# A change to a kernel

A Trainium2 kernel in raw Bass. Each change is traced through the code before it is run; then its result is given, and at the end why.

## The inputs

From the reference program:

~~~python
kernel_name = 'mk_flamingo_gated_d2_seqx_r8_0dd4af'
~~~

The reference program's inputs, by name, type and shape:

~~~text
x: float32 [16, 128, 128]
ctx_1024: float32 [16, 128, 128]
g_xattn: float32 [2]
g_ffn: float32 [2]
L0_xattn_Wk_w: float32 [128, 128]
L0_xattn_Wk_b: float32 [128]
L0_xattn_Wq_w: float32 [128, 128]
L0_xattn_Wq_b: float32 [128]
L0_xattn_Wv_w: float32 [128, 128]
L0_xattn_Wv_b: float32 [128]
L0_xattn_Wo_w: float32 [128, 128]
L0_xattn_Wo_b: float32 [128]
L0_ffn_gate_kernel: float32 [128, 8]
L0_ffn_w0_kernel: float32 [8, 128, 256]
L0_ffn_w1_kernel: float32 [8, 128, 256]
L0_ffn_wo_kernel: float32 [8, 256, 128]
L1_xattn_w_cq: float32 [128]
L1_xattn_b_cq: float32 []
L1_xattn_w_c: float32 [128]
L1_xattn_b_c: float32 []
L1_xattn_w_q: float32 [128]
L1_xattn_b_q: float32 []
L1_xattn_W_l: float32 [128, 512]
L1_xattn_b_l: float32 [128]
L1_ffn_w_gate: float32 [512, 128]
L1_ffn_w_up: float32 [512, 128]
L1_ffn_w_down: float32 [128, 512]
~~~

## The kernel

This version passes the check below. Parts that the changes do not touch are left out, as marked.

~~~python
from contextlib import ExitStack
import concourse.bass as bass
from concourse import mybir
ALU = mybir.AluOpType
ACT = mybir.ActivationFunctionType
AX = mybir.AxisListType
F32 = mybir.dt.float32
F32R = mybir.dt.float32r
BF16 = mybir.dt.bfloat16
U32 = mybir.dt.uint32
P = 128
BATCH = 16
PAIRS = BATCH // 2
TOK = 2 * P
HEADS = 16
DH = P // HEADS
HALF = P // 2
EXPERTS = 8
HID = 256
TILES = EXPERTS * HID // P
TPE = HID // P
INNER = 512
NI = INNER // P
EPS = 1e-5
ROUND = 1.5 * 2.0 ** 23
VSTEP = P + DH
SLOTS = 128
AT = {
    "sp.load_a": 0, "sp.store_parts": (56, 72), "sp.fetch_rows": (80, 80), "sp.load_res": 128, "sp.load_f": 384,
    "sp.store": 632,
    "pool.ct_lo": 0, "pool.a_rstd": 0, "pool.part3": (32, 48), "pool.head_sum": (104, 136, 168, 200),
    "pool.head_norm": (112, 144, 176, 208), "pool.x_res": 136, "pool.m_rstd": 240, "pool.top_probs": 280,
    "pool.f_rstd": 416, "pool.y_res": 416, "pool.f_prod": 488, "pool.g_rstd": 512,
    "act.ct_hi": 0, "act.a_xhi": 16, "act.part1": (24, 40), "act.part2": (33, 49),
    "act.head_exp": (104, 136, 168, 200), "act.o_t": (200, 224), "act.m_xhi": 256,
    "act.m_tanh": (264, 272, 280, 288, 296, 304, 312, 320, 328, 336, 344, 352, 360, 368, 376, 384),
    "act.top_exp": 272, "act.f_ct": 432, "act.f_exp": 448, "act.f_an": 456, "act.f_at": 464,
    "act.f_exp_max": 472, "act.f_c2q": 480, "act.g_qt": 528, "act.g_tanh": (536, 552, 568, 584),
    "act.g_pr": (592, 608), "act.g_pq": (596, 612), "act.g_pt": (600, 616),
    "pe.a_xt": 16, "pe.kq": (24, 40), "pe.scores": (96, 128, 160, 192), "pe.v": 120,
    "pe.weighted_v": (200, 200, 224, 224), "pe.out": (208, 232), "pe.m_xt": 256, "pe.gate": 264,
    "pe.up": (264, 272, 280, 288, 296, 304, 312, 320, 328, 336, 344, 352, 360, 368, 376, 384),
    "pe.down": (288, 304, 320, 336, 352, 368, 384, 400), "pe.f_ct": 432, "pe.f_scores": 440, "pe.f_at": 464,
    "pe.f_c2q": 480, "pe.f_z": 496, "pe.g_qt": 528, "pe.g_up": (536, 552, 568, 584), "pe.g_pt": (600, 616),
    "pe.g_down": (608, 624),
    "dve.a_stats": 0, "dve.a_norm": 8, "dve.a_xlo": 16, "dve.part_rest": (24, 40),
    "dve.head_max": (96, 128, 160, 192), "dve.head_shift": (97, 129, 161, 193),
    "dve.head_inv": (111, 143, 175, 207), "dve.v_diag": 120, "dve.x1": (216, 240), "dve.m_stats": 240,
    "dve.m_norm": 248, "dve.m_xlo": 256, "dve.logits": 264, "dve.top2": 264,
    "dve.m_u": (272, 280, 288, 296, 304, 312, 320, 328, 336, 344, 352, 360, 368, 376, 384, 392),
    "dve.m_h": (273, 281, 289, 297, 305, 313, 321, 329, 337, 345, 353, 361, 369, 377, 385, 393),
    "dve.weights": 284, "dve.y": (296, 312, 328, 344, 360, 376, 392, 408), "dve.f_stats": 416,
    "dve.f_norm": 424, "dve.f_max": 440, "dve.f_ainv": 456, "dve.f_max_max": 464, "dve.f_w14": 488,
    "dve.x3": 504, "dve.g_quant": 512, "dve.g_u": (544, 560, 576, 592), "dve.g_p": (545, 561, 577, 593),
    "dve.g_pquant": (562, 594), "dve.out": (616, 632),
}
LAST = max(max(v) if isinstance(v, tuple) else v for v in AT.values())
TURNS = PAIRS + LAST // SLOTS
LOOP_FROM, LOOP_TO = LAST // SLOTS + 1, PAIRS
class Pair:
    def __init__(self, i, c):
        self.i, self.c = i, c
        self.first = isinstance(i, int) and c == 0
    def count(self, per_pair, k):
        return self.i * per_pair + (self.c * per_pair + k)
    def before(self, n=1):
        return Pair(self.i, self.c - n)
    def rows(self):
        return slice(self.c, self.c + 1) if isinstance(self.i, int) else bass.ds(self.i + self.c, 1)
    def after(self):
        return Pair(self.i, self.c + 1) if not isinstance(self.i, int) or self.c + 1 < PAIRS else None
def due(turn, j, step, n=None):
    offset = AT[step] if n is None else AT[step][n]
    if (j - offset) % SLOTS:
        return None
    p = Pair(turn.i, turn.c - (offset - j) // SLOTS)
    return p if not isinstance(turn.i, int) or 0 <= p.c < PAIRS else None
def wait(eng, sem, value):
    if not isinstance(value, int) or value > 0:
        eng.wait_ge(sem, value)
def turns(eng, body):
    for t in range(LOOP_FROM):
        body(Pair(0, t))
    with eng.Fori(0, LOOP_TO - LOOP_FROM) as i:
        body(Pair(i, LOOP_FROM))
    for t in range(LOOP_TO, TURNS):
        body(Pair(0, t))
def build(nc, A, out):
    ctx = ExitStack()
    with ctx:
        def sb(name, shape, dt=F32):
            return ctx.enter_context(nc.sbuf_tensor(name, shape, dt))
        def bank(name, shape=(P, 512)):
            return ctx.enter_context(nc.psum_tensor(name, list(shape), F32))
        def sem(name):
            return ctx.enter_context(nc.semaphore(name))
# ... lines 97 to 126 left out
        ident = sb("ident", [P, P])
# ... lines 128 to 135 left out
        x_res = sb("x_res", [P, 2, P])
# ... lines 137 to 144 left out
        a_xlo = sb("a_xlo", [P, TOK], F32R)
        qk_parts = sb("qk_parts", [P, 2, 3, TOK], BF16)
        qk_rest = sb("qk_rest", [P, 2, TOK])
        k_rows = sb("k_rows", [P, HEADS // 2, TOK], BF16)
        q_rows = sb("q_rows", [P, HEADS // 2, TOK], BF16)
        v_diag = sb("v_diag", [P, 2, HEADS * VSTEP])
        head_max = sb("head_max", [P, 2, HALF])
        shifted = sb("shifted", [P, 2, HEADS, HALF])
        attn = sb("attn", [P, 2, HEADS, P])
        tree = sb("tree", [P, 15, HALF])
        head_inv = sb("head_inv", [P, HALF])
        o_t = sb("o_t", [P, 2, P])
        x1 = sb("x1", [P, 2, P])
        m_st = sb("m_st", [P, 2, 6])
        m_mv = sb("m_mv", [P, 2, 2])
        m_rs = sb("m_rs", [P, 2, 2])
        m_xn = sb("m_xn", [P, 2, P])
        m_xhi = sb("m_xhi", [P, TOK], F32R)
        m_xlo = sb("m_xlo", [P, TOK], F32R)
        logits = sb("logits", [P, 2, EXPERTS])
# ... lines 165 to 173 left out
        weights = sb("weights", [P, 2, EXPERTS])
        m_tanh = sb("m_tanh", [P, 2, TOK])
        m_u = sb("m_u", [P, 2, TOK])
        m_h = sb("m_h", [P, 4, TOK])
# ... lines 178 to 184 left out
        f_ct = sb("f_ct", [P, TOK])
# ... lines 186 to 190 left out
        f_ainv = sb("f_ainv", [P, 2])
        f_an = sb("f_an", [P, 2, P])
        f_at = sb("f_at", [P, TOK])
# ... lines 194 to 199 left out
        f_prod = sb("f_prod", [P, TOK])
        f_q2c = sb("f_q2c", [P, 2])
        f_w14 = sb("f_w14", [P, 2, P])
        y_res = sb("y_res", [P, 2, P])
# ... lines 204 to 228 left out
        ps_d = bank("ps_d")
        ps_a = bank("ps_a")
        ps_f = bank("ps_f")
        ps_g = bank("ps_g")
        parts_dram = nc.dram_tensor("parts_dram", (2, PAIRS, P, 3, TOK), BF16, kind="Internal").ap()
# ... lines 234 to 236 left out
        rows_in = [sem("k_rows_in"), sem("q_rows_in")]
# ... lines 238 to 280 left out
        def _(sp):
            def body(t):
                for j in range(SLOTS):
                    if p := due(t, j, "sp.load_a"):
# ... lines 285 to 288 left out
                        sp.sem_inc(s_sp_passed, 1)
                        sp.dma_start(x_in[:], x_d[p.rows()].rearrange("o s b d -> s (o b) d")).then_inc(ld_a, 16)
                        sp.dma_start(ct_in[:].rearrange("d (b s) -> d b s", b=2),
                                     ct_d[p.rows()].rearrange("o d b s -> d (o b) s")).then_inc(ld_a, 16)
                    for n in range(2):
                        if p := due(t, j, "sp.store_parts", n):
# ... lines 295 to 298 left out
                    for n, rows in enumerate((k_rows, q_rows)):
                        if p := due(t, j, "sp.fetch_rows", n):
                            sp.wait_ge(parts_out[n], p.count(16, 16))
                            sp.sem_inc(s_sp_passed, 1)
                            wait(sp, s_score, p.before().count(4, 4))
                            sp.sem_inc(s_sp_passed, 1)
                            at = 0
                            for a, reps in enumerate((3, 2, 1)):
                                for hq in range(2):
                                    lo = hq * HALF + at * DH
                                    for b in range(reps):
                                        part = a if n == 0 else b
                                        src = parts_dram[n][p.rows(), hq * HALF:(hq + 1) * HALF, part, :]
                                        sp.dma_start(rows[lo + b * DH:lo + (b + 1) * DH, :, :],
                                                     src.rearrange("o (j h) t -> (o j) h t", h=HEADS // 2)
                                                     ).then_inc(rows_in[n], 16)
                                at += reps
                    if p := due(t, j, "sp.load_res"):
                        wait(sp, s_x1, p.before().count(2, 2))
                        sp.sem_inc(s_sp_passed, 1)
                        sp.dma_start(x_res[:], x_d[p.rows()].rearrange("o s b d -> s (o b) d")).then_inc(ld_res, 16)
                    if p := due(t, j, "sp.load_f"):
                        wait(sp, s_fq, p.before().count(1, 1))
                        sp.sem_inc(s_sp_passed, 1)
                        sp.dma_start(ctx_in[:], c_d[p.rows()].rearrange("o s b d -> s (o b) d")).then_inc(ld_f, 16)
                        sp.dma_start(ctf_in[:].rearrange("d (b s) -> d b s", b=2),
                                     ct_d[p.rows()].rearrange("o d b s -> d (o b) s")).then_inc(ld_f, 16)
                    if p := due(t, j, "sp.store"):
                        sp.wait_ge(s_o, p.count(2, 2))
                        sp.sem_inc(s_sp_passed, 1)
                        sp.dma_start(o_d[p.rows()].rearrange("o s b d -> s (o b) d"), o_sb[:]).then_inc(stored, 16)
            turns(sp, body)
            sp.wait_ge(stored, 16 * PAIRS)
        @block.gpsimd
        def _(pool):
            pool.memset(ident[:], 0.0).then_inc(c_id, 1)
            pool.wait_ge(c_id, 1)
            pool.affine_select(out=ident[:], in_=ident[:], compare_op=ALU.not_equal, fill=1.0, base=0,
# ... lines 337 to 344 left out
            pool.wait_ge(c_id, 2)
            pool.tensor_copy(ident_bf[:], ident[:]).then_inc(c_misc, 1)
            pool.memset(v_diag[:], 0.0).then_inc(c_zero, 1)
            pool.wait_ge(c_misc, 7)
            def rstd(p, s_mv, s_rs, mv, rs, readers):
                pool.wait_ge(s_mv, p.count(2, 2))
                wait(pool, readers, p.before().count(2, 2))
                pool.tensor_tensor(rs[:, 0, :], mv[:, :, 1], eps_col[:], ALU.add).then_inc(s_rs, 1)
                pool.wait_ge(s_rs, p.count(2, 1))
                pool.tensor_tensor(rs[:, 1, :], rs[:, 0, :], minus_half[:], ALU.pow).then_inc(s_rs, 1)
            def body(t):
                for j in range(SLOTS):
# ... lines 357 to 369 left out
                    if p := due(t, j, "pool.top_probs"):
                        pool.wait_ge(s_texp, p.count(1, 1))
                        wait(pool, s_w12, p.before().count(4, 4))
                        pool.wait_ge(c_thh, 1)
                        pool.tensor_tensor(tsum[:], texp[:], ones[:, 0:2].unsqueeze(2), ALU.add).then_inc(s_tp, 1)
                        pool.tensor_tensor(texp[:], texp[:], th_half[:].unsqueeze(1).to_broadcast([P, 2, 1]),
                                           ALU.mult).then_inc(s_tp, 1)
# ... lines 377 to 385 left out
                    if p := due(t, j, "pool.y_res"):
                        wait(pool, s_x3, p.before().count(1, 1))
                        pool.wait_ge(s_y, p.count(2 * EXPERTS, 2 * EXPERTS))
                        pool.wait_ge(c_thbo, 2)
                        pool.tensor_tensor(y_res[:], y[:], bl_all[:].unsqueeze(1).to_broadcast([P, 2, P]),
# ... lines 391 to 393 left out
                    if p := due(t, j, "pool.f_prod"):
                        pool.wait_ge(s_fc2, p.count(1, 1))
                        wait(pool, s_fz, p.before().count(1, 1))
                        pool.tensor_tensor(f_prod[:], f_ct[:], f_c2q[:], ALU.mult).then_inc(s_fpr, 1)
                    if p := due(t, j, "pool.x_res"):
                        pool.wait_ge(ld_res, p.count(16, 16))
                        pool.wait_ge(c_thbo, 1)
                        pool.tensor_tensor(x_res[:], x_res[:], bo_all[:].unsqueeze(1).to_broadcast([P, 2, P]),
                                           ALU.add).then_inc(s_xb, 1)
                    for u in range(4):
                        b, k0 = u // 2, HALF * (u % 2)
                        e = attn[:, b, :, k0:k0 + HALF]
                        if p := due(t, j, "pool.head_sum", u):
                            pool.wait_ge(s_exp, p.count(4, u + 1))
                            wait(pool, s_hinv, p.count(4, u))
                            src, at, n = e, 0, HEADS // 2
                            lvl = 0
                            while n:
                                lvl += 1
                                dst = tree[:, at:at + n, :]
                                pool.tensor_tensor(dst, src[:, 0:n, :], src[:, n:2 * n, :], ALU.add).then_inc(s_tree, 1)
                                if n > 1:
                                    pool.wait_ge(s_tree, p.count(16, 4 * u + lvl))
                                src, at, n = dst, at + n, n // 2
                        if p := due(t, j, "pool.head_norm", u):
                            pool.wait_ge(s_hinv, p.count(4, u + 1))
                            pool.tensor_tensor(e, e, head_inv[:].unsqueeze(1).to_broadcast([P, HEADS, HALF]),
                                               ALU.mult).then_inc(s_attn, 1)
            turns(pool, body)
        @block.scalar
        def _(act):
            act.preload_act_table(ACT.Exp)
            for src, dst in (("wq", wqkv_raw[:, 0]), ("wk", wqkv_raw[:, 1]), ("wv", wqkv_raw[:, 2]),
                             ("bq", bqk[:, 0:1]), ("bk", bqk[:, 1:2])):
                act.dma_start(dst, A[src]).then_inc(w_attn, 16)
            act.dma_start(bv_all[:], A["bv"].partition_broadcast(P)).then_inc(w_attn, 16)
            act.dma_start(wo_t[:], A["wo"]).then_inc(w_attn, 16)
# ... lines 431 to 439 left out
            for i, src in enumerate(("w_cq", "w_q", "w_c")):
                act.dma_start(wcq[:, i:i + 1], A[src]).then_inc(w_fin, 16)
            for i, src in enumerate(("b_cq", "b_q", "b_c")):
                act.dma_start(bsum3[:, i:i + 1], A[src].partition_broadcast(P)).then_inc(w_fin, 16)
            act.dma_start(wl[:], A["wl"].rearrange("(k d) o -> d k o", d=P)).then_inc(w_fin, 16)
            act.dma_start(bl_all[:], A["bl"].partition_broadcast(P)).then_inc(w_fin, 16)
# ... lines 446 to 451 left out
            act.wait_ge(c_wq, 1)
            act.activation(wqkv_hi[:], wqkv_raw[:], ACT.Copy).then_inc(c_hi, 1)
            def body(t):
                for j in range(SLOTS):
                    if p := due(t, j, "act.ct_hi"):
                        act.wait_ge(ld_a, p.count(32, 32))
                        wait(act, s_v, p.before().count(1, 1))
                        act.activation(ct_hi[:], ct_in[:], ACT.Copy).then_inc(s_cthi, 1)
                    if p := due(t, j, "act.a_xhi"):
                        act.wait_ge(s_axt, p.count(1, 1))
                        act.activation(a_xhi[:], ps_a[:, 0:TOK], ACT.Copy).then_inc(s_axhi, 1)
                    for n in range(2):
                        if p := due(t, j, "act.part1", n):
# ... lines 465 to 468 left out
                        if p := due(t, j, "act.part2", n):
                            act.wait_ge(s_rest[n], p.count(1, 1))
                            act.activation(qk_parts[:, n, 1], qk_rest[:, n], ACT.Copy).then_inc(s_p2[n], 1)
                    for k in range(TILES):
                        if p := due(t, j, "act.m_tanh", k):
                            act.wait_ge(s_z, p.count(TILES, k + 1))
                            wait(act, s_mu, p.count(TILES, k - 1))
                            act.activation(m_tanh[:, k % 2], ps_z[k % 2][:, 0:TOK], ACT.Tanh,
                                           scale=0.5).then_inc(s_mt, 1)
                    if p := due(t, j, "act.m_xhi"):
                        act.wait_ge(s_mxt, p.count(1, 1))
                        wait(act, s_z, p.before().count(TILES, TILES))
                        act.activation(m_xhi[:], ps_a[:, 0:TOK], ACT.Copy).then_inc(s_mxhi, 1)
                    for u in range(4):
                        if p := due(t, j, "act.head_exp", u):
                            b, k0 = u // 2, HALF * (u % 2)
                            act.wait_ge(s_shift, p.count(4, u + 1))
                            wait(act, s_pv, p.before().count(2, b + 1))
                            act.activation(attn[:, b, :, k0:k0 + HALF], shifted[:, u % 2], ACT.Exp).then_inc(s_exp, 1)
                    for b in range(2):
                        if p := due(t, j, "act.o_t", b):
                            act.wait_ge(s_pv, p.count(2, b + 1))
                            wait(act, s_res, p.before().count(2, b + 1))
                            act.activation(o_t[:, b], ps_a[:, 0:P], ACT.Copy).then_inc(s_ot, 1)
                    if p := due(t, j, "act.top_exp"):
                        act.wait_ge(s_tdf, p.count(1, 1))
                        wait(act, s_tp, p.before().count(5, 5))
                        act.activation(texp[:], tdiff[:], ACT.Exp).then_inc(s_texp, 1)
                    if p := due(t, j, "act.f_ct"):
                        act.wait_ge(s_fct, p.count(1, 1))
                        wait(act, s_fz, p.before().count(1, 1))
                        act.activation(f_ct[:], ps_f[:, 0:TOK], ACT.Copy).then_inc(s_fcs, 1)
                        wait(act, s_fs, p.before().count(1, 1))
                        act.activation(f_ctq[:], ps_f[:, 0:TOK], ACT.Identity, scale=wcq[:, 0:1],
# ... lines 503 to 509 left out
                    if p := due(t, j, "act.f_an"):
                        act.wait_ge(s_fai, p.count(1, 1))
                        wait(act, s_fat, p.before().count(1, 1))
                        for b in range(2):
                            act.activation(f_an[:, b], f_a[:, b], ACT.Identity,
                                           scale=f_ainv[:, b:b + 1]).then_inc(s_fan, 1)
                    if p := due(t, j, "act.f_at"):
                        act.wait_ge(s_fat, p.count(1, 1))
                        wait(act, s_fq, p.before().count(1, 1))
                        act.activation(f_at[:], ps_f[:, 0:TOK], ACT.Copy).then_inc(s_fats, 1)
                    if p := due(t, j, "act.f_exp_max"):
                        act.wait_ge(s_fnmm, p.count(1, 1))
# ... lines 522 to 530 left out
                    if p := due(t, j, "act.f_c2q"):
                        act.wait_ge(s_fq, p.count(1, 1))
                        wait(act, s_fz, p.before().count(1, 1))
                        wait(act, s_fpr, p.before().count(1, 1))
                        act.activation(f_c2q[:], ps_f[:, 0:TOK], ACT.Copy).then_inc(s_fc2, 1)
                    if p := due(t, j, "act.g_qt"):
                        act.wait_ge(s_gqt, p.count(1, 1))
                        wait(act, s_gu, p.before().count(4, 4))
                        act.activation(g_qt[:], ps_g[:, 0:P].bitcast(BF16), ACT.Copy).then_inc(s_gqs, 1)
                    for u in range(4):
                        if p := due(t, j, "act.g_tanh", u):
# ... lines 542 to 545 left out
                    for b in range(2):
# ... lines 547 to 551 left out
                        if p := due(t, j, "act.g_pq", b):
                            act.wait_ge(s_gpr, p.count(2, b + 1))
                            wait(act, s_gpt, p.before().count(2, 2))
                            act.activation(g_pq[:, b], g_pr[:, b], ACT.Copy, bias=-ROUND).then_inc(s_gpq, 1)
                        if p := due(t, j, "act.g_pt", b):
                            act.wait_ge(s_gpt, p.count(2, b + 1))
                            wait(act, s_gd, p.before().count(2, 2))
                            act.activation(g_pt[:, b], ps_g[:, 0:TOK].bitcast(BF16), ACT.Copy).then_inc(s_gpts, 1)
                if t.first:
                    act.wait_ge(w_moe, 64)
                    act.activation(w01_hi[:], w01_raw[:], ACT.Copy).then_inc(c_mhi, 1)
                    act.activation(gate_hi[:], gate_raw[:], ACT.Copy).then_inc(c_mhi, 1)
            turns(act, body)
        @block.tensor
        def _(pe):
            def split_product(dst, hi_w, lo_w, hi_x, lo_x):
                pe.matmul(dst, hi_w, hi_x, start=True, stop=False)
                pe.matmul(dst, lo_w, hi_x, start=False, stop=False)
                return pe.matmul(dst, hi_w, lo_x, start=False, stop=True)
            def body(t):
                for j in range(SLOTS):
                    for u in range(4):
                        if p := due(t, j, "pe.scores", u):
                            b, k0 = u // 2, HALF * (u % 2)
                            if u == 0:
                                for n in range(2):
                                    pe.wait_ge(rows_in[n], p.count(192, 192))
                            wait(pe, s_shift, p.count(4, u))
                            for hp in range(HEADS // 2):
                                for hq in range(2):
                                    r = slice(hq * HALF, hq * HALF + 6 * DH)
                                    last = pe.matmul(ps_sc[:, hq, hp * HALF:(hp + 1) * HALF],
                                                     k_rows[r, hp, b * P:(b + 1) * P],
                                                     q_rows[r, hp, b * P + k0:b * P + k0 + HALF],
                                                     start=True, stop=True, tile_position=(hq * HALF, 0))
                            last.then_inc(s_score, 1)
                    if p := due(t, j, "pe.m_xt"):
                        if n := p.after():
                            pe.wait_ge(s_vd, n.count(2, 2))
                        pe.wait_ge(s_mxn, p.count(2, 2))
                        for b in range(2):
                            last = pe.transpose(ps_a[:, b * P:(b + 1) * P], m_xn[:, b], ident[:])
                        last.then_inc(s_mxt, 1)
                    if p := due(t, j, "pe.gate"):
                        pe.wait_ge(s_mxlo, p.count(1, 1))
                        if p.first:
                            pe.wait_ge(c_mlo, 2)
                        for b in range(2):
                            s = slice(b * P, (b + 1) * P)
                            last = split_product(ps_a[:, b * EXPERTS:(b + 1) * EXPERTS], m_xhi[:, s],
                                                 m_xlo[:, s], gate_hi[:], gate_lo[:])
                        last.then_inc(s_gate, 1)
                    if p := due(t, j, "pe.a_xt"):
                        if t.first:
                            pe.wait_ge(c_id, 2)
                            pe.wait_ge(c_misc, 7)
                        pe.wait_ge(s_axn, p.count(2, 2))
                        wait(pe, s_log, p.before(2).count(1, 1))
                        wait(pe, s_vd, p.before().count(2, 2))
                        for b in range(2):
                            last = pe.transpose(ps_a[:, b * P:(b + 1) * P], a_xn[:, b], ident[:])
                        last.then_inc(s_axt, 1)
                    if p := due(t, j, "pe.kq", 0):
                        if t.first:
                            pe.wait_ge(c_lo, 1)
                        pe.wait_ge(s_ctlo, p.count(1, 1))
                        pe.wait_ge(s_axlo, p.count(1, 1))
# ... lines 619 to 701 left out
                            for k in range(NI):
                                last = pe.matmul(ps_g[:, 0:P], g_pt[:, b, k * P:(k + 1) * P],
                                                 wf_q[:, 2, k * P:(k + 1) * P], start=(k == 0), stop=(k == NI - 1))
                            last.then_inc(s_gd, 1)
                    for b in range(2):
                        if p := due(t, j, "pe.weighted_v", 2 * b):
                            pe.wait_ge(s_attn, p.count(4, 2 * b + 2))
                            if b == 0:
                                pe.wait_ge(s_vd, p.count(2, 2))
                                wait(pe, s_log, p.before().count(1, 1))
                                if n := p.after():
                                    pe.wait_ge(s_rest[1], n.count(1, 1))
                            else:
                                pe.wait_ge(s_x1, p.count(2, 1))
                            for m in range(HEADS // 2):
                                pe.matmul(ps_a[:, 0:P], v_diag[:, b, m * P:(m + 1) * P], attn[:, b, m],
                                          start=(m == 0), stop=False)
                        if p := due(t, j, "pe.weighted_v", 2 * b + 1):
                            for m in range(HEADS // 2, HEADS):
                                last = pe.matmul(ps_a[:, 0:P], v_diag[:, b, m * P:(m + 1) * P], attn[:, b, m],
                                                 start=False, stop=(m == HEADS - 1))
                            last.then_inc(s_pv, 1)
                        if p := due(t, j, "pe.out", b):
                            pe.wait_ge(s_ot, p.count(2, b + 1))
                            pe.matmul(ps_a[:, 0:P], o_t[:, b], wo_t[:], start=True, stop=True).then_inc(s_res, 1)
                    for n in range(EXPERTS):
                        if p := due(t, j, "pe.down", n):
                            pe.wait_ge(s_mh, p.count(TILES, TPE * (n + 1)))
                            wait(pe, s_y, p.count(2 * EXPERTS, 2 * n))
                            for b in range(2):
                                for k in range(TPE):
                                    m = TPE * n + k
                                    last = pe.matmul(ps_d[:, b * P:(b + 1) * P], m_h[:, m % 4, b * P:(b + 1) * P],
                                                     wdn[:, m], start=(k == 0), stop=(k == TPE - 1))
                            last.then_inc(s_dn, 1)
                    for k in range(TILES):
                        if p := due(t, j, "pe.up", k):
                            if k == 0:
# ... lines 740 to 751 left out
        def _(dve):
# ... lines 753 to 760 left out
            dve.tensor_tensor(wqkv_lo[:], wqkv_raw[:], wqkv_hi[:].bitcast(F32), ALU.subtract).then_inc(c_lo, 1)
            def stats(p, src, st, mv, s_st, s_mv, reader):
                wait(dve, s_mv, p.before().count(2, 2))
                for b in range(2):
                    dve.bn_stats(st[:, b], src[:, b]).then_inc(s_st, 1)
                wait(dve, reader, p.before().count(2, 2))
                for b in range(2):
                    dve.wait_ge(s_st, p.count(2, b + 1))
                    dve.sem_inc(s_passed, 1)
                    dve.bn_aggr(mv[:, b], st[:, b]).then_inc(s_mv, 1)
            def normalise(p, dst, src, mv, rs, s_rs, s_done):
                dve.wait_ge(s_rs, p.count(2, 2))
                for b in range(2):
                    dve.tensor_scalar(dst[:, b], src[:, b], mv[:, b, 0:1], rs[:, 1, b:b + 1], ALU.subtract,
                                      ALU.mult).then_inc(s_done, 1)
            def body(t):
                for j in range(SLOTS):
                    for u in range(4):
# ... lines 779 to 784 left out
                        if p := due(t, j, "dve.head_shift", u):
                            sc = ps_sc[:].rearrange("p a (h k) -> p (a h) k", k=HALF)
                            dve.wait_ge(s_hmax, p.count(4, u + 1))
                            wait(dve, s_exp, p.count(4, u - 1))
                            dve.tensor_tensor(shifted[:, u % 2], sc,
                                              head_max[:, u % 2].unsqueeze(1).to_broadcast([P, HEADS, HALF]),
                                              ALU.subtract).then_inc(s_shift, 1)
                        if p := due(t, j, "dve.head_inv", u):
                            dve.wait_ge(s_tree, p.count(16, 4 * u + 4))
                            wait(dve, s_attn, p.count(4, u))
                            dve.reciprocal(head_inv[:], tree[:, 14]).then_inc(s_hinv, 1)
                    if p := due(t, j, "dve.f_stats"):
                        dve.wait_ge(s_y, p.count(2 * EXPERTS, 2 * EXPERTS))
                        stats(p, y, f_st, f_mv, s_fst, s_fmv, s_fc)
                    if p := due(t, j, "dve.f_norm"):
                        wait(dve, s_fq, p.before().count(1, 1))
                        normalise(p, f_c, y, f_mv, f_rs, s_frs, s_fc)
                    if p := due(t, j, "dve.m_xlo"):
                        dve.wait_ge(s_mxhi, p.count(1, 1))
                        dve.tensor_tensor(m_xlo[:], ps_a[:, 0:TOK], m_xhi[:].bitcast(F32),
                                          ALU.subtract).then_inc(s_mxlo, 1)
                    if p := due(t, j, "dve.logits"):
                        dve.wait_ge(s_gate, p.count(1, 1))
                        wait(dve, s_topi, p.before().count(2, 2))
                        dve.tensor_copy(logits[:], ps_a[:, 0:2 * EXPERTS].rearrange("p (b n) -> p b n", b=2)
                                        ).then_inc(s_log, 1)
                    for k in range(TILES):
                        if p := due(t, j, "dve.m_u", k):
                            dve.wait_ge(s_mt, p.count(TILES, k + 1))
                            wait(dve, s_mh, p.count(TILES, k - 1))
                            z = ps_z[k % 2]
                            dve.scalar_tensor_tensor(m_u[:, k % 2], m_tanh[:, k % 2], 1.0, z[:, 0:TOK], ALU.add,
                                                     ALU.mult).then_inc(s_mu, 1)
                        if p := due(t, j, "dve.m_h", k):
                            z = ps_z[k % 2]
                            dve.wait_ge(s_mu, p.count(TILES, k + 1))
                            wait(dve, s_dn, p.count(EXPERTS, k // TPE - 1))
                            dve.tensor_tensor(m_h[:, k % 4], m_u[:, k % 2], z[:, TOK:2 * TOK],
                                              ALU.mult).then_inc(s_mh, 1)
                    if p := due(t, j, "dve.top2"):
                        dve.wait_ge(s_log, p.count(1, 1))
                        for b in range(2):
                            dve.sem_inc(s_passed, 1)
                            dve.max(top[:, b], logits[:, b]).then_inc(s_top, 1)
                        for b in range(2):
                            dve.wait_ge(s_top, p.count(2, b + 1))
                            dve.sem_inc(s_passed, 1)
                            dve.max_index(top_no[:, b], top[:, b], logits[:, b]).then_inc(s_topi, 1)
                        wait(dve, s_texp, p.before().count(1, 1))
                        dve.tensor_tensor(tdiff[:], top[:, :, 1:2], top[:, :, 0:1], ALU.subtract).then_inc(s_tdf, 1)
# ... lines 835 to 837 left out
                    for n in range(EXPERTS):
                        if p := due(t, j, "dve.y", n):
                            dve.wait_ge(s_dn, p.count(EXPERTS, n + 1))
                            if n == 0:
                                dve.wait_ge(s_w, p.count(1, 1))
                                wait(dve, s_fyb, p.before().count(1, 1))
                                wait(dve, s_fc, p.before().count(2, 2))
                            for b in range(2):
                                if n:
                                    dve.wait_ge(s_y, p.count(2 * EXPERTS, 2 * n - 1 + b))
                                dve.scalar_tensor_tensor(y[:, b], ps_d[:, b * P:(b + 1) * P],
                                                         weights[:, b, n:n + 1], (y if n else x1)[:, b],
                                                         ALU.mult, ALU.add).then_inc(s_y, 1)
                    if p := due(t, j, "dve.weights"):
                        dve.wait_ge(s_tp, p.count(5, 5))
# ... lines 853 to 858 left out
                        dve.wait_ge(s_w12, p.count(4, 4))
                        wait(dve, s_y, p.before().count(2 * EXPERTS, 2 * EXPERTS))
                        dve.tensor_tensor(weights[:], w_first[:], w_second[:], ALU.add).then_inc(s_w, 1)
                    for b in range(2):
                        if p := due(t, j, "dve.x1", b):
                            dve.wait_ge(s_res, p.count(2, b + 1))
                            dve.wait_ge(s_xb, p.count(1, 1))
                            wait(dve, s_y, p.before().count(2 * EXPERTS, 2))
                            dve.scalar_tensor_tensor(x1[:, b], ps_a[:, 0:P], th[:, 0:1], x_res[:, b], ALU.mult,
                                                     ALU.add).then_inc(s_x1, 1)
# ... lines 869 to 1025 left out
def kernel(**inputs):
# ... lines 1027 to 1050 left out
    aps = {k: nc.dram_tensor(f"in_{k}", a.shape, mybir.dt.from_np(a.dtype), kind="ExternalInput").ap()
           for k, a in arrays.items()}
    out = nc.dram_tensor("out", (BATCH, P, P), F32, kind="ExternalOutput").ap()
# ... lines 1054 to 1057 left out
~~~

## The check

Each version is built for the chip and then run in the instruction-level simulator with its race detector on. The run must end, and the outputs must be finite and agree with the reference within bounds. A version can fail by a data race, a semaphore race, a deadlock, NaN or inf, wrong values, a read of memory that it has not written, or a refusal by the build. The simulator fills memory that was never written with NaN and refuses most reads of bytes that still belong to an earlier tile.

## Change 1, to the kernel above

~~~diff
--- before.py
+++ after.py
@@ -29,28 +29,28 @@
     "sp.load_a": 0, "sp.store_parts": (56, 72), "sp.fetch_rows": (80, 80), "sp.load_res": 128, "sp.load_f": 384,
     "sp.store": 632,
     "pool.ct_lo": 0, "pool.a_rstd": 0, "pool.part3": (32, 48), "pool.head_sum": (104, 136, 168, 200),
-    "pool.head_norm": (112, 144, 176, 208), "pool.x_res": 136, "pool.m_rstd": 240, "pool.top_probs": 280,
-    "pool.f_rstd": 416, "pool.y_res": 416, "pool.f_prod": 488, "pool.g_rstd": 512,
+    "pool.head_norm": (112, 144, 176, 208), "pool.x_res": 136, "pool.m_rstd": 240, "pool.top_probs": 272,
+    "pool.f_rstd": 376, "pool.y_res": 377, "pool.f_prod": 488, "pool.g_rstd": 512,
     "act.ct_hi": 0, "act.a_xhi": 16, "act.part1": (24, 40), "act.part2": (33, 49),
     "act.head_exp": (104, 136, 168, 200), "act.o_t": (200, 224), "act.m_xhi": 256,
-    "act.m_tanh": (264, 272, 280, 288, 296, 304, 312, 320, 328, 336, 344, 352, 360, 368, 376, 384),
-    "act.top_exp": 272, "act.f_ct": 432, "act.f_exp": 448, "act.f_an": 456, "act.f_at": 464,
+    "act.m_tanh": (266, 272, 278, 284, 290, 296, 302, 308, 314, 320, 326, 332, 338, 344, 350, 356),
+    "act.top_exp": 270, "act.f_ct": 432, "act.f_exp": 448, "act.f_an": 456, "act.f_at": 464,
     "act.f_exp_max": 472, "act.f_c2q": 480, "act.g_qt": 528, "act.g_tanh": (536, 552, 568, 584),
     "act.g_pr": (592, 608), "act.g_pq": (596, 612), "act.g_pt": (600, 616),
     "pe.a_xt": 16, "pe.kq": (24, 40), "pe.scores": (96, 128, 160, 192), "pe.v": 120,
     "pe.weighted_v": (200, 200, 224, 224), "pe.out": (208, 232), "pe.m_xt": 256, "pe.gate": 264,
-    "pe.up": (264, 272, 280, 288, 296, 304, 312, 320, 328, 336, 344, 352, 360, 368, 376, 384),
-    "pe.down": (288, 304, 320, 336, 352, 368, 384, 400), "pe.f_ct": 432, "pe.f_scores": 440, "pe.f_at": 464,
+    "pe.up": (266, 272, 278, 284, 290, 296, 302, 308, 314, 320, 326, 332, 338, 344, 350, 356),
+    "pe.down": (280, 292, 304, 316, 328, 340, 352, 364), "pe.f_ct": 432, "pe.f_scores": 440, "pe.f_at": 464,
     "pe.f_c2q": 480, "pe.f_z": 496, "pe.g_qt": 528, "pe.g_up": (536, 552, 568, 584), "pe.g_pt": (600, 616),
     "pe.g_down": (608, 624),
     "dve.a_stats": 0, "dve.a_norm": 8, "dve.a_xlo": 16, "dve.part_rest": (24, 40),
     "dve.head_max": (96, 128, 160, 192), "dve.head_shift": (97, 129, 161, 193),
     "dve.head_inv": (111, 143, 175, 207), "dve.v_diag": 120, "dve.x1": (216, 240), "dve.m_stats": 240,
-    "dve.m_norm": 248, "dve.m_xlo": 256, "dve.logits": 264, "dve.top2": 264,
-    "dve.m_u": (272, 280, 288, 296, 304, 312, 320, 328, 336, 344, 352, 360, 368, 376, 384, 392),
-    "dve.m_h": (273, 281, 289, 297, 305, 313, 321, 329, 337, 345, 353, 361, 369, 377, 385, 393),
-    "dve.weights": 284, "dve.y": (296, 312, 328, 344, 360, 376, 392, 408), "dve.f_stats": 416,
-    "dve.f_norm": 424, "dve.f_max": 440, "dve.f_ainv": 456, "dve.f_max_max": 464, "dve.f_w14": 488,
+    "dve.m_norm": 248, "dve.m_xlo": 256, "dve.logits": 265, "dve.top2": 268,
+    "dve.m_u": (270, 276, 282, 288, 294, 300, 306, 312, 318, 324, 330, 336, 342, 348, 354, 360),
+    "dve.m_h": (271, 277, 283, 289, 295, 301, 307, 313, 319, 325, 331, 337, 343, 349, 355, 361),
+    "dve.weights": 274, "dve.y": (286, 298, 310, 322, 334, 346, 358, 370), "dve.f_stats": 374,
+    "dve.f_norm": 380, "dve.f_max": 440, "dve.f_ainv": 456, "dve.f_max_max": 464, "dve.f_w14": 488,
     "dve.x3": 504, "dve.g_quant": 512, "dve.g_u": (544, 560, 576, 592), "dve.g_p": (545, 561, 577, 593),
     "dve.g_pquant": (562, 594), "dve.out": (616, 632),
 }
@@ -151,8 +151,8 @@
         head_max = sb("head_max", [P, 2, HALF])
         shifted = sb("shifted", [P, 2, HEADS, HALF])
         attn = sb("attn", [P, 2, HEADS, P])
-        tree = sb("tree", [P, 15, HALF])
-        head_inv = sb("head_inv", [P, HALF])
+        tree = sb("tree", [P, 2, 15, HALF])
+        head_inv = sb("head_inv", [P, 2, HALF])
         o_t = sb("o_t", [P, 2, P])
         x1 = sb("x1", [P, 2, P])
         m_st = sb("m_st", [P, 2, 6])
@@ -306,12 +306,13 @@
                             for a, reps in enumerate((3, 2, 1)):
                                 for hq in range(2):
                                     lo = hq * HALF + at * DH
-                                    for b in range(reps):
-                                        part = a if n == 0 else b
-                                        src = parts_dram[n][p.rows(), hq * HALF:(hq + 1) * HALF, part, :]
-                                        sp.dma_start(rows[lo + b * DH:lo + (b + 1) * DH, :, :],
-                                                     src.rearrange("o (j h) t -> (o j) h t", h=HEADS // 2)
-                                                     ).then_inc(rows_in[n], 16)
+                                    parts = slice(a, a + 1) if n == 0 else slice(0, reps)
+                                    src = parts_dram[n][p.rows(), hq * HALF:(hq + 1) * HALF, parts, :]
+                                    src = src.rearrange("o (j h) r t -> (o r) j h t", h=HEADS // 2)
+                                    if n == 0 and reps > 1:
+                                        src = src.to_broadcast([reps, DH, HEADS // 2, TOK])
+                                    sp.dma_start(rows[lo:lo + reps * DH, :, :],
+                                                 src).then_inc(rows_in[n], 16)
                                 at += reps
                     if p := due(t, j, "sp.load_res"):
                         wait(sp, s_x1, p.before().count(2, 2))
@@ -405,19 +406,19 @@
                         e = attn[:, b, :, k0:k0 + HALF]
                         if p := due(t, j, "pool.head_sum", u):
                             pool.wait_ge(s_exp, p.count(4, u + 1))
-                            wait(pool, s_hinv, p.count(4, u))
+                            wait(pool, s_hinv, p.count(4, u - 1))
                             src, at, n = e, 0, HEADS // 2
                             lvl = 0
                             while n:
                                 lvl += 1
-                                dst = tree[:, at:at + n, :]
+                                dst = tree[:, u % 2, at:at + n, :]
                                 pool.tensor_tensor(dst, src[:, 0:n, :], src[:, n:2 * n, :], ALU.add).then_inc(s_tree, 1)
                                 if n > 1:
                                     pool.wait_ge(s_tree, p.count(16, 4 * u + lvl))
                                 src, at, n = dst, at + n, n // 2
                         if p := due(t, j, "pool.head_norm", u):
                             pool.wait_ge(s_hinv, p.count(4, u + 1))
-                            pool.tensor_tensor(e, e, head_inv[:].unsqueeze(1).to_broadcast([P, HEADS, HALF]),
+                            pool.tensor_tensor(e, e, head_inv[:, u % 2].unsqueeze(1).to_broadcast([P, HEADS, HALF]),
                                                ALU.mult).then_inc(s_attn, 1)
             turns(pool, body)
         @block.scalar
@@ -478,7 +479,7 @@
                     if p := due(t, j, "act.m_xhi"):
                         act.wait_ge(s_mxt, p.count(1, 1))
                         wait(act, s_z, p.before().count(TILES, TILES))
-                        act.activation(m_xhi[:], ps_a[:, 0:TOK], ACT.Copy).then_inc(s_mxhi, 1)
+                        act.activation(m_xhi[:], ps_d[:, 0:TOK], ACT.Copy).then_inc(s_mxhi, 1)
                     for u in range(4):
                         if p := due(t, j, "act.head_exp", u):
                             b, k0 = u // 2, HALF * (u % 2)
@@ -575,7 +576,7 @@
                             b, k0 = u // 2, HALF * (u % 2)
                             if u == 0:
                                 for n in range(2):
-                                    pe.wait_ge(rows_in[n], p.count(192, 192))
+                                    pe.wait_ge(rows_in[n], p.count(96, 96))
                             wait(pe, s_shift, p.count(4, u))
                             for hp in range(HEADS // 2):
                                 for hq in range(2):
@@ -586,11 +587,10 @@
                                                      start=True, stop=True, tile_position=(hq * HALF, 0))
                             last.then_inc(s_score, 1)
                     if p := due(t, j, "pe.m_xt"):
-                        if n := p.after():
-                            pe.wait_ge(s_vd, n.count(2, 2))
+                        wait(pe, s_y, p.before().count(2 * EXPERTS, 2 * EXPERTS))
                         pe.wait_ge(s_mxn, p.count(2, 2))
                         for b in range(2):
-                            last = pe.transpose(ps_a[:, b * P:(b + 1) * P], m_xn[:, b], ident[:])
+                            last = pe.transpose(ps_d[:, b * P:(b + 1) * P], m_xn[:, b], ident[:])
                         last.then_inc(s_mxt, 1)
                     if p := due(t, j, "pe.gate"):
                         pe.wait_ge(s_mxlo, p.count(1, 1))
@@ -598,7 +598,7 @@
                             pe.wait_ge(c_mlo, 2)
                         for b in range(2):
                             s = slice(b * P, (b + 1) * P)
-                            last = split_product(ps_a[:, b * EXPERTS:(b + 1) * EXPERTS], m_xhi[:, s],
+                            last = split_product(ps_d[:, b * EXPERTS:(b + 1) * EXPERTS], m_xhi[:, s],
                                                  m_xlo[:, s], gate_hi[:], gate_lo[:])
                         last.then_inc(s_gate, 1)
                     if p := due(t, j, "pe.a_xt"):
@@ -606,7 +606,6 @@
                             pe.wait_ge(c_id, 2)
                             pe.wait_ge(c_misc, 7)
                         pe.wait_ge(s_axn, p.count(2, 2))
-                        wait(pe, s_log, p.before(2).count(1, 1))
                         wait(pe, s_vd, p.before().count(2, 2))
                         for b in range(2):
                             last = pe.transpose(ps_a[:, b * P:(b + 1) * P], a_xn[:, b], ident[:])
@@ -708,7 +707,6 @@
                             pe.wait_ge(s_attn, p.count(4, 2 * b + 2))
                             if b == 0:
                                 pe.wait_ge(s_vd, p.count(2, 2))
-                                wait(pe, s_log, p.before().count(1, 1))
                                 if n := p.after():
                                     pe.wait_ge(s_rest[1], n.count(1, 1))
                             else:
@@ -727,6 +725,8 @@
                     for n in range(EXPERTS):
                         if p := due(t, j, "pe.down", n):
                             pe.wait_ge(s_mh, p.count(TILES, TPE * (n + 1)))
+                            if n == 0:
+                                pe.wait_ge(s_log, p.count(1, 1))
                             wait(pe, s_y, p.count(2 * EXPERTS, 2 * n))
                             for b in range(2):
                                 for k in range(TPE):
@@ -791,8 +791,8 @@
                                               ALU.subtract).then_inc(s_shift, 1)
                         if p := due(t, j, "dve.head_inv", u):
                             dve.wait_ge(s_tree, p.count(16, 4 * u + 4))
-                            wait(dve, s_attn, p.count(4, u))
-                            dve.reciprocal(head_inv[:], tree[:, 14]).then_inc(s_hinv, 1)
+                            wait(dve, s_attn, p.count(4, u - 1))
+                            dve.reciprocal(head_inv[:, u % 2], tree[:, u % 2, 14]).then_inc(s_hinv, 1)
                     if p := due(t, j, "dve.f_stats"):
                         dve.wait_ge(s_y, p.count(2 * EXPERTS, 2 * EXPERTS))
                         stats(p, y, f_st, f_mv, s_fst, s_fmv, s_fc)
@@ -801,12 +801,12 @@
                         normalise(p, f_c, y, f_mv, f_rs, s_frs, s_fc)
                     if p := due(t, j, "dve.m_xlo"):
                         dve.wait_ge(s_mxhi, p.count(1, 1))
-                        dve.tensor_tensor(m_xlo[:], ps_a[:, 0:TOK], m_xhi[:].bitcast(F32),
+                        dve.tensor_tensor(m_xlo[:], ps_d[:, 0:TOK], m_xhi[:].bitcast(F32),
                                           ALU.subtract).then_inc(s_mxlo, 1)
                     if p := due(t, j, "dve.logits"):
                         dve.wait_ge(s_gate, p.count(1, 1))
                         wait(dve, s_topi, p.before().count(2, 2))
-                        dve.tensor_copy(logits[:], ps_a[:, 0:2 * EXPERTS].rearrange("p (b n) -> p b n", b=2)
+                        dve.tensor_copy(logits[:], ps_d[:, 0:2 * EXPERTS].rearrange("p (b n) -> p b n", b=2)
                                         ).then_inc(s_log, 1)
                     for k in range(TILES):
                         if p := due(t, j, "dve.m_u", k):
~~~

### Trace

1. Hunks in order.
 - AT: MLP slots are compressed (up/tanh step 6, m_u, m_h, down, y). Also moved are logits 265, top2 268, top_exp 270, top_probs 272, weights 274, f_stats 374, f_rstd 376, y_res 377, f_norm 380.
 - `tree` becomes [P,2,15,64] and `head_inv` [P,2,64].
 - fetch_rows issues 6 DMAs per tensor instead of 12, with a 4-D source, broadcast for K.
 - head_sum and head_norm use slot u%2; the s_hinv wait falls to u-1.
 - m_xhi, m_xt, gate, m_xlo and logits move from ps_a to ps_d.
 - scores waits for 96 instead of 192.
 - m_xt loses its s_vd wait and gains s_y. a_xt and weighted_v lose s_log. down n=0 gains s_log.
 - head_inv waits s_attn at u-1.

2. Turn structure. LAST remains 632, so TURNS = 8+4 = 12, LOOP_FROM = 5, LOOP_TO = 8. All offsets map to j = offset%128, in range. The tuples for up, tanh, m_u and m_h have 16 entries; down and y have 8.

3. MLP chain, first tiles. up0 266, tanh0 266, m_u0 270, m_h0 271; up1 272, m_u1 276, m_h1 277; down0 280 needs s_mh 2, present at 277. y0 286 needs s_dn 1 and s_w. down1 292 needs m_h3 at 289 and y0 at 286. m_h4 at 295 needs down0 at 280. tanh2 at 278 needs m_u0 at 270.
 Middle: down4 at 328 needs m_h9 at 325 and y3 at 322. Last: m_h15 361, down7 364, y7 370, f_stats 374. Every producer slot precedes its consumer slot. pe.up's own waits are partly left out; a reuse wait on m_h(k-2) is met, since m_h0 at 271 precedes up2 at 278.

4. Could the routing chain now deadlock? gate 264, logits 265, top2 268, top_exp 270, top_probs 272, weights 274, y0 286. On ACT, top_exp (j=14) sits between tanh0 (j=10) and tanh1 (j=16). On DVE, top2 (j=12) precedes m_u0 (j=14), and weights (j=18) follows m_h0 (j=15). On Pool, top_probs (j=16) is coded before head_norm 1 (also j=16) and after head_sum 1 (j=8), which needs head_exp 1 at j=8. `dve.head_inv` 1 is j=15, before weights. No slot waits on a later one, so this closes.

5. Final-block moves. f_stats j=118, f_rstd j=120, y_res j=121, f_norm j=124. y_res waits `s_x3` of the previous pair: x3 offset 504 = 3*128+120 belongs to exactly that pair, in the same turn at j=120. Pool's f_rstd ahead of y_res needs only f_stats at j=118. f_norm waits s_fq of the previous pair, 480-128 = 352.
 f_w14 of the previous pair is at 360 and x3 at 376, both DVE work before 380, and f_z at 368 is before x3. The next pair's y0 at 414 still waits s_fyb and s_fc. The body of x3 is left out, but its slot stays ahead of f_norm.

6. ps_d ownership. m_xt of pair p waits `s_y, p.before().count(16,16)`; the last y of the previous pair is at 370-128 = 242 < 256. For pair 0 the value is 0 and is skipped. ACT reads after s_mxt, DVE after s_mxhi, and gate overwrites columns 0:16 after s_mxlo, which also implies both reads ended. logits waits s_gate. down0 waits `s_log, p.count(1, 1)`, so its matmul cannot meet the DVE copy. Later downs follow on the PE queue and wait s_y. No pair of engines is left loose on this bank. The gate groups run one after the other, each opened with start=True, on disjoint columns; the second's clearing of the bits leaves the first finished group's data intact, as the Trainium skill says under the PSUM rules.

7. ps_a after the removals. Remaining users are attention products. s_log guarded only the old logits read in this bank, and m_xt's s_vd guarded v against m_xt's overwrite. Neither access is in ps_a now. weighted_v b=0 keeps s_vd and the next pair's s_rest[1]; a_xt keeps s_vd of the previous pair. Whether pe.v waits on s_x1 lies in the left-out lines; those are unchanged, and its slot 120 follows the previous x1 at 112.

8. `tree` slots. head_sum u overwrites the slot of u-2; its reader is reciprocal u-2, whose increment brings s_hinv to u-1. That is the value waited. u=0 gives 4p-1, i.e. reciprocal 2 of the previous pair, same slot 0; pair 0 gives -1, skipped. For u=1 the wait is 4p, reciprocal 3, slot 1.
 Does s_tree now get met by different increments? The value 16p+4u+1 needs both the fourth level of u-1 and level 1 of u. Pool's cross-level wait therefore covers the write it reads. DVE waits 4u+4, all four levels of u. The count holds.

9. `head_inv` slots. reciprocal u overwrites what head_norm u-2 read; s_attn at u-1 says that ended. head_norm u reads slot u%2 after s_hinv u+1. In-place `e` is normalised only after s_hinv, which implies the sum's first level read it.

10. fetch_rows. Loop a gives reps 3,2,1, two halves each: 6 DMAs, 96 per pair, matching `p.count(96, 96)`. Values, a=0, hq=0: K source slice part 0:1 becomes [1,8,8,256], broadcast to [3,8,8,256]; destination rows[0:24] is [24,8,256]. Row b*8+j receives part a, index j, as before. For Q, r runs 0..reps-1, so row b*8+j receives part b, again as before. Next lo is 24 for 16 rows, then 40 for 8, ending at 48 = 6*DH.
 Element counts agree: 3*8*8*256 = 24*8*256. Ranks differ, 4 against 3; whether the builder accepts that is not printed. A repeated source is allowed by the Trainium skill's DMA rules (only destinations must name each element once), and the destination walks partitions through dim 0. `(o r)` merges a size-1 dim, legal also under a dynamic row.

11. Space. Growth is 15*64*4 + 64*4 = 4096 bytes per partition. The total cannot be formed because many tensors are left out; the printed ones are well under the 208 KiB usable.

12. Weighing. No data race, semaphore race or cycle was found. The riskiest new access is m_xt's write into ps_d, closed by the s_y wait, with `pe.wait_ge(s_log, p.count(1, 1))` closing the other end. The residue is the build's acceptance of the unequal DMA ranks, and space. The forecast is a pass.

Verdict before the run: it passes the check (chance of passing: 80 in 100).

### Result

The version passed the check.

## Why change 1 passed

A near version deadlocked:

~~~text
DeadlockException: Deadlock detected!
simulate(): machine quiescent with 7 timeline(s) still parked — deadlock:
  Core 0: DVE waits for PL, PL waits for DVE.
  The program has branches, so an instruction said to be still to come may never run.
  Core 0: DVE is stuck at I-4850 (EventSemaphore, just before kernel.py:848): s_fyb (Sem190) is 0 and must be >= 1. PL I-592 (TensorTensor, kernel.py:391) would add 1, but comes 3 instructions after I-587, where PL is stuck; 5 more instructions would add to it.
[cut]
~~~

From that version to this one:

~~~diff
--- before.py
+++ after.py
@@ -31,5 +31,5 @@
     "pool.ct_lo": 0, "pool.a_rstd": 0, "pool.part3": (32, 48), "pool.head_sum": (104, 136, 168, 200),
     "pool.head_norm": (112, 144, 176, 208), "pool.x_res": 136, "pool.m_rstd": 240, "pool.top_probs": 272,
-    "pool.f_rstd": 416, "pool.y_res": 416, "pool.f_prod": 488, "pool.g_rstd": 512,
+    "pool.f_rstd": 376, "pool.y_res": 377, "pool.f_prod": 488, "pool.g_rstd": 512,
     "act.ct_hi": 0, "act.a_xhi": 16, "act.part1": (24, 40), "act.part2": (33, 49),
     "act.head_exp": (104, 136, 168, 200), "act.o_t": (200, 224), "act.m_xhi": 256,
@@ -50,6 +50,6 @@
     "dve.m_u": (270, 276, 282, 288, 294, 300, 306, 312, 318, 324, 330, 336, 342, 348, 354, 360),
     "dve.m_h": (271, 277, 283, 289, 295, 301, 307, 313, 319, 325, 331, 337, 343, 349, 355, 361),
-    "dve.weights": 274, "dve.y": (286, 298, 310, 322, 334, 346, 358, 370), "dve.f_stats": 416,
-    "dve.f_norm": 424, "dve.f_max": 440, "dve.f_ainv": 456, "dve.f_max_max": 464, "dve.f_w14": 488,
+    "dve.weights": 274, "dve.y": (286, 298, 310, 322, 334, 346, 358, 370), "dve.f_stats": 374,
+    "dve.f_norm": 380, "dve.f_max": 440, "dve.f_ainv": 456, "dve.f_max_max": 464, "dve.f_w14": 488,
     "dve.x3": 504, "dve.g_quant": 512, "dve.g_u": (544, 560, 576, 592), "dve.g_p": (545, 561, 577, 593),
     "dve.g_pquant": (562, 594), "dve.out": (616, 632),
~~~

In `dve.y`, n == 0 waits `s_fyb, p.before().count(1, 1)` and `s_fc, p.before().count(2, 2)`. Compressing the MLP moved y0 from 296 to 286. On the previous pair's scale that is 286 + 128 = 414. Every DVE step that feeds those two semaphores, directly or through Pool's queue, must therefore be issued before that y0.

The near version left `dve.f_stats`, `pool.f_rstd` and `pool.y_res` at 416 and `dve.f_norm` at 424. DVE reached pair 1's y0 first and stopped at `s_fyb` 0, needing 1. Pool could not reach y_res. It likely stopped in f_rstd on `pool.wait_ge(s_mv, p.count(2, 2))`, whose increments come from f_stats, still behind y0 on DVE. The message gives the mutual wait and the s_fyb add after I-587, but does not print Pool's semaphore. Even past that, the `s_fc` wait would have stopped DVE on its own later f_norm (not run).

This version places them at 374, 376, 377 and 380, after the last y at 370 and before 414. The previously passing kernel was safe too. Its y0 fell at 424, f_stats and y_res were at 416, and f_norm, also at 424, is written ahead of `dve.y` in the body.

The deciding rule comes from the code: each engine waits in its own program order, so a producer slotted behind a blocked wait on the same engine never runs.

On a chip. No chip run of this version is shown, and a pass in the simulator leaves that open.

The trace in hindsight. The forecast was right. Step 5 decided it: it listed f_stats, f_rstd, y_res and f_norm at j=118, 120, 121 and 124 and noted that y0 at 414 waits `s_fyb` and `s_fc`. It used 414 for reuse of y and f_c, never stating that the old slots would close a cycle. Step 12 then named m_xt's write as the riskiest place.

False in step 5: "Pool's f_rstd ahead of y_res needs only f_stats"; `rstd` also has `wait(pool, readers, p.before().count(2, 2))`. False as worded in step 3: "Every producer slot precedes its consumer slot"; `pe.up` and `act.m_tanh` share a slot for every k (266 and 266 for k = 0). That is harmless, because they are on different engines and the semaphore orders them.

Other recounted numbers hold. Steps 3, 5 and 7 leaned on left-out bodies of pe.up, x3 and pe.v. Step 10's doubt about 4-D against 3-D DMA operands and step 11's about space are settled for this build by the pass.

To carry over. When a software-pipelined slot table moves one step earlier, take each of its waits on the previous pair, add 128 to its slot, and check that the whole producer chain, including helpers on the same engine queue, comes before that number, or at it and earlier in the body.
